# A change to a kernel

A Trainium2 kernel in Tile. Each change is traced through the code before it is run; then its result is given, and at the end why.

## The inputs

From the reference program:

~~~python
kernel_name = 'mk_sandwich_d1_jaxref_r4_2899e7'
_drawn_inputs = setup_inputs
def setup_inputs(seed: int=0):
    np.random.seed(seed)
    _w = jnp.asarray
    def _L0_attn_setup():
        import jax, jax.numpy as jnp
        import numpy as np
        B, S, DIM, HD = (64, 200, 256, 128)
        BASE = 10000.0
        def _rope(t, cos, sin):
            tr = t[..., 0::2]
            ti = t[..., 1::2]
            rr = tr * cos - ti * sin
            ri = tr * sin + ti * cos
            return jnp.stack([rr, ri], axis=-1).reshape(t.shape)
        key = jax.random.key(seed)
        ks = jax.random.split(key, 5)
        x = jax.random.normal(ks[0], (B, S, DIM), jnp.float32)
        si = DIM ** (-0.5)
        so = HD ** (-0.5)
        wq = jax.random.normal(ks[1], (HD, DIM), jnp.float32) * si
        wk = jax.random.normal(ks[2], (HD, DIM), jnp.float32) * si
        wv = jax.random.normal(ks[3], (HD, DIM), jnp.float32) * si
        wo = jax.random.normal(ks[4], (DIM, HD), jnp.float32) * so
        return {'x': x, 'wq': wq, 'wk': wk, 'wv': wv, 'wo': wo}
    _L0_attn_in = _L0_attn_setup()
    def _L0_ffn_setup():
        import jax, jax.numpy as jnp
        import numpy as np
        EPS = 1e-09
        RMS_EPS = 1e-06
        TOP_K = 2
        LOOPS = 2
        def _rmsnorm(x, w):
            var = jnp.mean(x * x, axis=-1, keepdims=True)
            return x * jax.lax.rsqrt(var + RMS_EPS) * w
        def _swiglu(x, w1, w3, w2):
            h = jax.nn.silu(x @ w1) * (x @ w3)
            return h @ w2
        key = jax.random.key(seed)
        ks = jax.random.split(key, 5)
        B, S, D, F, E = (4, 512, 256, 512, 8)
        z = jax.random.normal(ks[0], (B, S, D), dtype=jnp.float32)
        norm_w = jnp.ones((D,), dtype=jnp.float32)
        router_w = jax.random.normal(ks[1], (D, E), dtype=jnp.float32) * 0.02
        w1 = jax.random.normal(ks[2], (E, D, F), dtype=jnp.float32) * 0.02
        w3 = jax.random.normal(ks[3], (E, D, F), dtype=jnp.float32) * 0.02
        w2 = jax.random.normal(ks[4], (E, F, D), dtype=jnp.float32) * 0.02
        return {'z': z, 'norm_w': norm_w, 'router_w': router_w, 'w1': w1, 'w3': w3, 'w2': w2}
    _L0_ffn_in = _L0_ffn_setup()
    _d = {'L0_attn_x': _L0_attn_in['x'], 'L0_attn_wq': _L0_attn_in['wq'], 'L0_attn_wk': _L0_attn_in['wk'], 'L0_attn_wv': _L0_attn_in['wv'], 'L0_attn_wo': _L0_attn_in['wo'], 'L0_ffn_norm_w': _L0_ffn_in['norm_w'], 'L0_ffn_router_w': _L0_ffn_in['router_w'], 'L0_ffn_w1': _L0_ffn_in['w1'], 'L0_ffn_w3': _L0_ffn_in['w3'], 'L0_ffn_w2': _L0_ffn_in['w2']}
    _x0 = _d['L0_attn_x']
    _d['L0_attn_x'] = jax.random.normal(jax.random.fold_in(jax.random.key(seed), 1), (2, 2048, 256), dtype=_x0.dtype)
    del _x0
    return _d
def setup_inputs(seed=0):
    import zlib
    import numpy as np
    out = dict(_drawn_inputs(seed))
    spreads = {'L0_ffn_norm_w': (1.0, 0.6)}
    factors = {'L0_ffn_router_w': 4.253, 'L0_ffn_w1': 3.705, 'L0_ffn_w3': 3.655, 'L0_ffn_w2': 3.656}
    for name, (base, spread) in spreads.items():
        noise = np.random.default_rng([zlib.crc32(name.encode()), seed]).standard_normal(out[name].shape)
        drawn = base * np.exp(spread * noise) if base else spread * noise
        out[name] = jnp.asarray(drawn.astype(out[name].dtype))
    for name, factor in factors.items():
        out[name] = (out[name] * factor).astype(out[name].dtype)
    return out
~~~

## The kernel

This version passes the check below. Parts that the changes do not touch are left out, as marked.

~~~python
import itertools
import math
from contextlib import ExitStack
import concourse.bass as bass
import concourse.tile as tile
from concourse import mybir
from concourse._compat import with_exitstack
from concourse.masks import make_identity
F32 = mybir.dt.float32
I32 = mybir.dt.int32
BF16 = mybir.dt.bfloat16
AF = mybir.ActivationFunctionType
ALU = mybir.AluOpType
AX = mybir.AxisListType
PSUM = bass.MemoryType.PSUM
DRAM = bass.MemoryType.DRAM
P = 128
G = 4
LN_EPS = 1e-5
RMS_EPS = 1e-6
TOPK_EPS = 1e-9
LOOPS = 2
TOP_K = 2
# ... lines 24 to 40 left out
):
    nc = tc.nc
    ctx.enter_context(tc.manual_schedule())
    B, S, D = x.shape
    HD = wq.shape[0]
    E, _, F = w1.shape
    ND = D // P
    NF = F // P
    TB = G * P
    NT = S // P
    NBS = S // TB
    NB = B * NBS
    SCALE = 1.0 / math.sqrt(HD)
    T = B * NT
    NX = TOP_K * T + E - 1
    SPLIT = NT + 2
    GROUPS = ((0, SPLIT), (SPLIT, T))
    NM = max(t1 - t0 for t0, t1 in GROUPS)
    FULL = TOP_K * SPLIT
    WHOLE = FULL - (E - 1)
    Z = D + E
    WE = 2 * ND * F + NF * Z
    R = D + 1
# ... lines 64 to 66 left out
    left = dict(side="left")
    right = dict(side="right")
    const = ctx.enter_context(tc.tile_pool(name="const", bufs=1, **left))
    wpool = ctx.enter_context(tc.tile_pool(name="experts", bufs=1, **left))
    small = ctx.enter_context(tc.tile_pool(name="small", bufs=4, **left))
    dram = ctx.enter_context(tc.tile_pool(name="scratch", bufs=1, space=DRAM))
    bigs = [ctx.enter_context(ExitStack()) for _ in range(B)]
    x1d = [
        dram.tile([P, 2, D], F32, name=f"x1d{i}", tag=f"x1d{i}") for i in range(T // 2)
    ]
    given = [
        dram.tile([(NX + 2 * T) * P, Z if l < LOOPS - 1 else D], F32, name=f"given{l}", tag=f"given{l}")
        for l in range(LOOPS)
    ]
    zd = [dram.tile([T * P, R], F32, name=f"zd{l}", tag=f"zd{l}") for l in range(LOOPS)]
    def zrows(l, i):
        return zd[l][2 * i * P : 2 * (i + 1) * P, :].rearrange("(p t) d -> p t d", p=P)
    ident = const.tile([P, P], F32, name="ident")
    make_identity(nc, ident)
    neg_half = const.tile([P, NM], F32, name="neg_half")
    nc.gpsimd.memset(neg_half, -0.5)
    ones = const.tile([P, max(P, E * NM)], F32, name="ones")
    nc.gpsimd.memset(ones, 1.0)
    before = const.tile([P, P], F32, name="before")
    order = const.tile([P, E, 1], F32, name="order")
    index = const.tile([P, E], F32, name="index")
    spare = const.tile([P, NX], F32, name="spare")
    first_row = const.tile([P, NX], F32, name="first_row")
    column = const.tile([P, P], F32, name="column")
    low = const.tile([P, 1], F32, name="low")
    high = const.tile([P, TOP_K, T], F32, name="high")
# ... lines 98 to 110 left out
        def numbers(dst, **what):
            n = dst.shape[1]
            i = yw.rearrange("p t e -> p (t e)")[:, :n].bitcast(I32)
            k = [n for _, n in what["pattern"]]
            if len(k) == 3:
                nc.gpsimd.iota(
                    i.rearrange("p (a b c) -> p a b c", b=k[1], c=k[2]), **what
                )
            else:
                nc.gpsimd.iota(i, **what)
            nc.vector.tensor_copy(dst, i)
# ... lines 122 to 131 left out
    csum = const.tile([P, E], F32, name="csum")
    woT = const.tile([P, D + E], F32, name="woT")
    mvs = const.tile([P, 3, T, 2], F32, name="mvs")
    rds = const.tile([P, 4, T], F32, name="rds")
    gains = const.tile([P, LOOPS, TOP_K, T], F32, name="gains")
    yw = const.tile([P, T, E], F32, name="yw")
    xw = const.tile([P, T, E], F32, name="xw")
    raw = yw
    wr = const.tile([P, ND, E], F32, name="wr")
    nwp = const.tile([P, ND, 1], F32, name="nwp")
    wall = wpool.tile([P, E, WE], F32, name="wall")
    def rsqrt(dst, src, eps):
        n = dst.shape[1]
        v = small.tile([P, G], F32, tag="rs_v", name="rs_v")
        nc.vector.tensor_scalar_add(v[:, :n], src, eps)
        nc.gpsimd.tensor_tensor(dst, v[:, :n], neg_half[:, :n], ALU.pow)
    def ln_stats(src, n, kept=None):
        st = small.tile([P, G, 6], F32, tag="ln_st", name="ln_st")
        if kept is None:
            mv = small.tile([P, G, 2], F32, tag="ln_mv", name="ln_mv")
            rstd = small.tile([P, G], F32, tag="ln_rstd", name="ln_rstd")
# ... lines 153 to 161 left out
    def ln_bias(mv, rstd, n):
        nb = small.tile([P, G], F32, tag="ln_nb", name="ln_nb")
        nc.vector.scalar_tensor_tensor(
            nb[:, :n], mv[:, :n, 0], -1.0, rstd[:, :n], ALU.mult, ALU.mult
        )
        return nb
    def ln_apply(dst, src, mv, rstd, t):
        nc.vector.tensor_scalar(
            dst, src, mv[:, t, 0:1], rstd[:, t : t + 1], ALU.subtract, ALU.mult
        )
    def spread(dst, src, n):
        w = 32 * n
        for b in range(4):
            nc.sync.dma_start(
                out=dst[32 * b : 32 * (b + 1)],
                in_=src[w * b : w * (b + 1)].rearrange("(c q) f -> q c f", q=32),
            )
    def load_expert(e):
        a = ND * F
        spread(wall[:, e, :a].rearrange("p (c f) -> p c f", c=ND), w1[e], ND)
        spread(wall[:, e, a : 2 * a].rearrange("p (c f) -> p c f", c=ND), w3[e], ND)
        spread(wall[:, e, 2 * a :].rearrange("p (c d) -> p c d", c=NF)[:, :, :D], w2[e], NF)
    def scale_expert(e):
        a = ND * F
        w = wall[:, e, : 2 * a].rearrange("p (j c f) -> p j c f", j=2, c=ND)
        for c in range(ND):
            nc.gpsimd.tensor_scalar_mul(w[:, :, c, :], w[:, :, c, :], nwp[:, c, :])
            yield
    def load_blocks(dst, rows, i, n, engines=(nc.sync,) * 4):
        w = D // 4
        return [
            engines[b].dma_start(
                out=dst[32 * b : 32 * (b + 1), :].rearrange("t (a d) -> t a d", d=w),
                in_=rows[i * P : (i + n) * P, b * w : (b + 1) * w].rearrange(
                    "(a t) d -> t a d", t=32
                ),
            )
            for b in range(4)
        ]
    def turn_blocks(dst, src):
        n = dst.shape[1]
        nc.vector.transpose(
            out=dst.rearrange("p c (a t) -> p a c t", t=32),
            in_=src.rearrange("p (a c d) -> p a c d", a=4, c=n),
        )
    SLOT, HALF = 16, 8
    STEP = 4
    bulk = nc.gpsimd
    sent = [[] for _ in range(LOOPS)]
    class Turn:
        def __init__(self, loop, g, other=None):
            self.loop, self.g, self.other = loop, g, other
            self.t0, t1 = GROUPS[g]
            self.n = t1 - self.t0
            self.ts = slice(self.t0, t1)
            self.token = self.to = None
            self.lo, self.hi = (0, FULL + E - 1) if g == 0 else (WHOLE, NX)
        def rows_(self, l):
            z = fp.tile([P, NM, Z], F32, tag="z", name="z", bufs=1)
            self.z, self.spare = z[:, : self.n, :], z[:, self.n :, :D]
            self.loaded, self.of_loop = 0, l
        def load(self):
            i = self.loaded
            if 2 * i < self.n:
                bulk.dma_start(
                    out=self.z[:, 2 * i : 2 * i + 2, :D],
                    in_=zrows(self.of_loop, self.t0 // 2 + i)[:, :, :D],
                )
                self.loaded += 1
        def load_given(self, loop, i, engine, y=None):
            w = given[loop].shape[1]
            if y is None:
                y = fp.tile([P, 4, Z], F32, tag="given", name="given", bufs=4)[:, :, :w]
            r = NX * P + 4 * P * (self.t0 // 2 + i)
            rows = given[loop][r : r + 4 * P, :].rearrange("(p a) d -> p a d", p=P)
            parts = [(y, rows)]
            if isinstance(y, list):
                parts = [(part, rows[:, 2 * t : 2 * t + 2, :]) for t, part in enumerate(y)]
            for part, of in parts:
                j = engine.dma_start(out=part, in_=of)
                tc.declare_no_dep(
                    j.ins,
                    group=f"sent{loop}",
                    keep=[k.ins for k in sent[loop][: self.hi]],
                    reason="rows of the other group",
                )
                tc.add_to_no_dep_group(f"taken{loop}", j.ins)
            return y
        def gain(self, loop, i, k, t):
            t += self.t0 + 2 * i
            return gains[:, loop, k, t : t + 1]
        def add_first(self, loop, i, y):
            w = y.shape[2]
            for t in range(2):
                z = self.z[:, 2 * i + t, :w]
                second = y[:, 2 * t + 1, :]
                nc.scalar.mul(second, second, self.gain(loop, i, 1, t))
                nc.vector.scalar_tensor_tensor(
                    z, y[:, 2 * t, :], self.gain(loop, i, 0, t), z, ALU.mult, ALU.add
                )
        def add_second(self, i, y):
            z = self.z[:, 2 * i : 2 * i + 2, : y.shape[2]]
            nc.gpsimd.tensor_tensor(
                z, z, y.rearrange("p (t k) d -> p t k d", k=2)[:, :, 1, :], ALU.add
            )
        def first_logits(self):
            n, ts = self.n, self.ts
            full = [P, n, E]
            def col(a):
                return a.rearrange("p (t o) -> p t o", o=1).to_broadcast(full)
            def one(tag):
                return rpool.tile([P, NM], F32, tag=tag, name=tag)[:, :n]
            def by_token(tag):
                t = rpool.tile([P, E, NM], F32, tag=tag, name=tag)
                return t.rearrange("p e t -> p (e t)")[:, : n * E].rearrange(
                    "p (t e) -> p t e", e=E
                )
# ... lines 279 to 304 left out
        def logits(self):
# ... lines 306 to 311 left out
            ms = rpool.tile([P, NM], F32, tag="fl_sd", name="ms")[:, :n]
            rms = rpool.tile([P, NM], F32, tag="fl_sh", name="rms")[:, :n]
            lg = self.lg.rearrange("p e t -> p t e")
            done, part = 0, None
            for i in range(n // 2 + 4):
# ... lines 317 to 336 left out
                if 0 <= i - 2 < n // 2:
                    for t in range(2 * i - 4, 2 * i - 2):
                        sq = rpool.tile([P, D], F32, tag="sq", name="sq")
# ... lines 340 to 346 left out
                yield 10 if i < n // 2 else 6
            assert part is None and not y
        def store(self, i):
            bulk.dma_start(
                out=zrows(self.loop, self.t0 // 2 + i), in_=self.z[:, 2 * i : 2 * i + 2, :R]
            )
        def tile_(self, tag):
            return rpool.tile([P, E, NM], F32, tag=tag, name=tag)[:, :, : self.n]
        def first_of_largest(self, s, tag):
            full = [P, E, self.n]
            m = rpool.tile([P, 1, NM], F32, tag=f"{tag}_m", name=f"{tag}_m")[:, :, : self.n]
            km = rpool.tile([P, 1, NM], F32, tag="km", name="km")[:, :, : self.n]
# ... lines 359 to 367 left out
        def route(self, pool, tag):
# ... lines 369 to 372 left out
            m = rpool.tile([P, 1, NM], F32, tag="lgm", name="lgm")[:, :, :n]
# ... lines 374 to 380 left out
            yield 4
            m1, oh1 = yield from self.first_of_largest(s, "t1")
            s2 = self.tile_("sco2")
            nc.vector.scalar_tensor_tensor(s2, oh1, -2.0, s, ALU.mult, ALU.add)
            m2, oh2 = yield from self.first_of_largest(s2, "t2")
            ch = rpool.tile([P, E * NM], F32, tag="ch", name="ch")[:, : E * n]
            nc.vector.tensor_add(ch.rearrange("p (e t) -> p e t", e=E), oh1, oh2)
            den = rpool.tile([P, 1, NM], F32, tag="den", name="den")[:, :, :n]
# ... lines 389 to 396 left out
            yield 8
            pc = pool.tile([P, 2, E * NM], F32, tag=tag, name="pc")[:, :, : E * n]
# ... lines 399 to 401 left out
            cumf = rpool.tile([P, E * NM], F32, tag="cum", name="cum")[:, : E * n]
# ... lines 403 to 406 left out
            posf = rpool.tile([P, E * NM], F32, tag="pos", name="pos")[:, : E * n]
# ... lines 408 to 411 left out
            def small_(tag):
                return rpool.tile([P, E, 1], F32, tag=tag, name=tag)
# ... lines 414 to 417 left out
            yield 3
            more, tiles = self.tile_("sco2"), small_("tiles")
            end, off, thr, to = small_("end"), small_("off"), small_("thr"), small_("to")
            rest = small_("rest")
            steps = (
                first_row[:, :n].rearrange("p (o t) -> p o t", o=1).to_broadcast(full)
            )
            if self.g == 0:
                nc.vector.tensor_scalar_add(rest, num, -float(P))
                nc.vector.tensor_tensor(more, rest.to_broadcast(full), steps, ALU.is_ge)
            else:
                nc.vector.scalar_tensor_tensor(
                    rest, num, -float(P), self.other.over, ALU.add, ALU.add
                )
                nc.vector.tensor_tensor(more, rest.to_broadcast(full), steps, ALU.is_gt)
            nc.vector.tensor_reduce(tiles[:, :, 0], more, AX.X, ALU.add)
            nc.vector.tensor_tensor_scan(
                end[:, :, 0], ones[:, :E], tiles[:, :, 0], 0.0, ALU.mult, ALU.add
            )
            yield 4
            if self.g == 0:
                self.over, self.shared = small_("over"), small_("shared")
                nc.vector.scalar_tensor_tensor(
                    self.over, tiles, -float(P), num, ALU.mult, ALU.add
                )
                nc.vector.tensor_scalar_add(
                    self.shared[:, :, 0], index, end[:, E - 1 :, 0]
                )
                nc.vector.tensor_tensor(off, end, tiles, ALU.subtract)
                nc.vector.scalar_tensor_tensor(
                    off, off, float(P), first, ALU.mult, ALU.subtract
# ... lines 449 to 473 left out
            both = [
                rpool.tile([P, TOP_K, NM], t, tag=tag, name=tag)[:, :, :n]
# ... lines 476 to 488 left out
        def tables(self):
            w = self.hi - self.lo
            where = first_row[:, self.lo : self.hi]
            def row(tag):
                return rpool.tile([P, NX - WHOLE + 1], F32, tag=tag, name=tag)[:, :w]
            past = rpool.tile([P, NX - WHOLE + 1, E], F32, tag="past", name="past")[:, :w]
# ... lines 495 to 525 left out
            self.expert = rpool.tile([P, w], I32, tag=f"expert{self.g}", name="expert")
            nc.vector.tensor_copy(self.expert, clip)
            yield
        def lists(self, pool, tag, keep):
# ... lines 530 to 533 left out
            self.acc = rpool.tile([P, 2, wide], F32, tag=f"list{self.g}", name="list")[:, :, :w]
# ... lines 535 to 537 left out
            for h in range(parts + (3 if keep else 2)):
                if keep and h - 3 == parts - 1:
                    nc.vector.tensor_copy(self.acc, ps)
                i = h - 2
                if 0 <= i < parts:
                    rows, numbers, c = made.pop(i)
                    if not keep or i == 0:
                        ps = pool.tile([P, 2, wide], F32, tag=tag, name="ps_l")[:, :, :w]
                    pairs = [(k, j) for k in range(TOP_K) for j in range(c)]
                    for k, j in pairs:
                        nc.tensor.matmul(
                            ps,
                            lhsT=rows[:, k, j, :],
                            rhs=numbers[:, k, j],
                            start=((k, j) == pairs[0] and (not keep or i == 0)),
                            stop=((k, j) == pairs[-1] and (not keep or i == parts - 1)),
                        )
                    if not keep:
                        yield STEP
                        if i == 0:
                            nc.vector.tensor_copy(self.acc, ps)
                        else:
                            nc.vector.tensor_add(self.acc, self.acc, ps)
                if h < parts:
                    t = h * C
                    c = min(C, n - t)
                    rows = rpool.tile([P, TOP_K, C, P], BF16, tag="rows", name="rows", bufs=3)
                    numbers = rpool.tile(
                        [P, TOP_K, C, 2, wide], BF16, tag="numbers", name="numbers", bufs=3
                    )[:, :, :, :, :w]
                    def spread_(a, size):
                        return (
                            a[:, :, t : t + c]
                            .rearrange("p k (t o) -> p k t o", o=1)
                            .to_broadcast([P, TOP_K, c, size])
                        )
                    def same(a):
                        return a.rearrange("p (k t s) -> p k t s", k=1, t=1).to_broadcast(
                            [P, TOP_K, c, a.shape[1]]
                        )
# ... lines 578 to 580 left out
                    one, two = (numbers[:, :, :c, v, :] for v in range(2))
                    nc.vector.tensor_tensor(one, spread_(self.at, w), same(tiles), ALU.is_equal)
                    nc.vector.tensor_tensor(
                        two, one, spread_(high[:, :, self.ts], w), ALU.mult
                    )
                    nc.vector.tensor_scalar_mul(one, one, low)
                    made[h] = rows, numbers, c
                    next(tables, None)
                    yield 8 if keep else STEP
                else:
# ... lines 591 to 600 left out
            def row(tag, kind=F32):
                return rpool.tile([P, NX - WHOLE], kind, tag=tag, name=tag)[:, :m]
# ... lines 603 to 607 left out
            nc.vector.tensor_single_scalar(some, acc[:, 0, :], 0.0, ALU.is_gt)
            self.token, part, of = (row(tag, I32) for tag in (f"token{self.g}", "part", "of"))
            nc.vector.tensor_copy(self.token, more)
            nc.vector.tensor_scalar(
                part, self.token, P - 1, 2, ALU.bitwise_and, ALU.logical_shift_left
            )
            nc.vector.tensor_scalar(
                of, self.token, 7, 3, ALU.logical_shift_right, ALU.bitwise_and
            )
            yield 5
            nc.vector.tensor_tensor(part, part, of, ALU.bitwise_or)
            nc.vector.tensor_single_scalar(
                self.token, self.token, 4 * P * (T // 2 - 1), ALU.bitwise_and
            )
            nc.vector.tensor_tensor(self.token, self.token, part, ALU.bitwise_or)
            nc.vector.tensor_copy(number, self.token)
            nc.vector.tensor_single_scalar(
# ... lines 625 to 635 left out
        def before(self, pool, tag, keep=True):
            self.lg = rpool.tile([P, E, NM], F32, tag="lg", name="lg")[:, :, : self.n]
            if self.loop == 0:
                yield from self.first_logits()
            else:
                yield from self.logits()
# ... lines 642 to 665 left out
        def load_x1(self, i, x1=None):
            if x1 is None:
                x1 = fp.tile([P, 2, D], F32, tag="x1", name="x1", bufs=3)
            bulk.dma_start(out=x1, in_=x1d[self.t0 // 2 + i])
            return x1
        def fetch(self, loop, cost):
            self.rows_(loop)
            for _ in range(self.n // 2):
                self.load()
                yield cost
# ... lines 676 to 698 left out
        def ready(self):
            yield from self.fetch(self.loop, 5)
            self.x1, self.diagonals = [], []
            for i in range(self.n // 2):
# ... lines 703 to 706 left out
                else:
                    while loaded < NJ:
                        yield HALF
                    x1 = spool.tile([P, 2, R], F32, tag="xg", name="x1_g", bufs=2)[:, :, :D]
                self.x1.append(self.load_x1(i, x1))
                for t in (2 * i, 2 * i + 1):
                    if t < 9:
                        d = (
                            rpool.tile([P, 3, P], F32, tag="rows", name="diagonal", bufs=3)
# ... lines 716 to 719 left out
                    else:
                        d = (
                            rpool.tile([P, 2, P], F32, tag="numbers", name="diagonal_n", bufs=3)
# ... lines 723 to 729 left out
        def last(self):
# ... lines 731 to 735 left out
            for i, (pool, tag, bufs) in enumerate(banks):
                sums.append(pool.tile([P, 2, D], F32, tag=tag, name="sum", bufs=bufs))
# ... lines 738 to 745 left out
            for i in range(n):
                if i < 4:
                    part = None
                elif i < 6:
                    part = fp.tile([P, 4, D], F32, tag="gb", name="given_b", bufs=2)
                else:
                    part = [
                        fp.tile([P, 2, D], F32, tag="g", name="given_g", bufs=2)
                        for _ in range(2)
                    ]
                part = self.load_given(self.loop, i, engines[i % 2], part)
                if i < 6:
                    part = [part[:, :2, :], part[:, 2:, :]]
                y.append(part)
            def weigh(i):
                for t in range(2):
                    second = y[i][t][:, 1, :]
                    nc.scalar.mul(second, second, self.gain(self.loop, i, 1, t))
# ... lines 764 to 766 left out
            for i in range(n + 3):
# ... lines 768 to 779 left out
                for end in ends[max(i - 3, 0) : i + 1][::-1]:
                    next(end, None)
    turns = []
    for loop in range(LOOPS):
        first = Turn(loop, 0)
        turns.append((first, Turn(loop, 1, first)))
    A = ND * F
    AHEAD = 4
    KEEP = 6
    GATHER = 8
    TURN = 2
    BACK = 4
    LAG = 5
    class Job:
        def __init__(self, loop, i):
            self.loop, self.i = loop, i
            self.turn = turns[loop][0 if i < WHOLE else 1]
            self.first = self.second = None
        def row(self, table):
            i = self.i - self.turn.lo
            return table[:, i : i + 1]
        def gather(self):
            k = self.i % 2
            if k == 0:
                self.xg = spool.tile([P, 2, R], F32, tag="xg", name="xg", bufs=2)
            else:
                self.xg = self.before.xg
            i = nc.gpsimd.indirect_dma_start(
                out=self.xg[:, k, :],
                out_offset=None,
                in_=zd[self.loop][: (SPLIT if self.i < WHOLE else T) * P, :],
                in_offset=bass.IndirectOffsetOnAxis(ap=self.row(self.turn.token), axis=0),
            )
            nc.gpsimd.memset(small.tile([1, 1], F32, tag="gap", name="gap"), 0.0)
        def keep(self, other):
            n = 1 if other is None else 2
            self.xs = dram.tile([P, 2, R], F32, tag="xs", name="xs", bufs=4)
            nc.sync.dma_start(out=self.xs[:, :n, :], in_=self.xg[:, :n, :])
        def load(self, other):
            n = 1 if other is None else 2
            xb = spool.tile([P, 2, D], F32, tag="xb", name="xb", bufs=3)
            rms = spool.tile([P, 2, 1], F32, tag="rms", name="rms", bufs=8)
# ... lines 822 to 832 left out
        def turned(self):
            self.xT = fp.tile([P, ND, P], F32, tag="xT", name="xT", bufs=3)
            turn_blocks(self.xT, self.xb)
        def hidden(self):
            self.e = nc.tensor.value_load(
                self.row(self.turn.expert)[0:1], min_val=0, max_val=E - 1
            )
            p1 = ps_h.tile([P, F], F32, tag="p1", name="p1", bufs=2)
            p3 = ps_h.tile([P, F], F32, tag="p3", name="p3", bufs=3)
            for j, ps in enumerate((p1, p3)):
                for c in range(ND):
                    o = j * A + c * F
                    nc.tensor.matmul(
                        ps,
                        lhsT=self.xT[:, c, :],
                        rhs=wall[:, bass.ds(self.e, 1), o : o + F].rearrange("p o f -> p (o f)"),
                        start=(c == 0),
                        stop=(c == ND - 1),
                    )
            self.a = fp.tile([P, F], F32, tag="a", name="a")
            nc.scalar.activation(self.a, p1, AF.Silu, scale=self.rms)
            self.p3 = p3
        def gate(self):
            g = fp.tile([P, F], F32, tag="g", name="g")
            nc.vector.tensor_tensor(g, self.a, self.p3, ALU.mult)
            if self.second is None:
                gd = self.first.gd
            else:
                gd = self.gd = dram.tile([2 * P, F], F32, tag="gd", name="gd", bufs=5)
            nc.sync.dma_start(out=gd[:P] if self.second is not None else gd[P:], in_=g)
        def hidden_back(self):
            gb = fp.tile([P, 2, F], F32, tag="gb", name="gb")
            w = F // 4
            for b in range(4):
                nc.sync.dma_start(
                    out=gb[32 * b : 32 * (b + 1)].rearrange("t k (a d) -> t (k a) d", d=w),
                    in_=self.gd[:, b * w : (b + 1) * w].rearrange("(a t) d -> t a d", t=32),
                )
            self.gb, self.second.gb = gb[:, 0, :], gb[:, 1, :]
        def turn_hidden(self):
            self.gT = fp.tile([P, NF, P], F32, tag="gT", name="gT", bufs=3)
            turn_blocks(self.gT, self.gb)
        def mix(self):
            py = ps_y.tile([P, Z], F32, tag="y", name="py")
# ... lines 877 to 887 left out
        def give(self):
            w = self.py.shape[1]
            y = fp.tile([P, Z], F32, tag="y", name="y", bufs=3)[:, :w]
            nc.scalar.mul(y, self.py, self.rms)
            i = nc.gpsimd.indirect_dma_start(
                out=given[self.loop],
                out_offset=bass.IndirectOffsetOnAxis(ap=self.row(self.turn.to), axis=0),
                in_=y,
                in_offset=None,
            )
            nc.gpsimd.memset(small.tile([1, 1], F32, tag="gap", name="gap"), 0.0)
            for other in (f"sent{self.loop}", f"taken{self.loop}"):
                tc.declare_no_dep(i.ins, group=other, reason="other rows")
            tc.add_to_no_dep_group(f"sent{self.loop}", i.ins)
            sent[self.loop].append(i)
    jobs = [Job(l, i) for l in range(LOOPS) for i in range(NX)]
    NJ = len(jobs)
# ... lines 905 to 909 left out
    def pair(m):
        return (jobs[m], jobs[m + 1]) if jobs[m].i + 1 < NX else (jobs[m], None)
    def fetch_rows(m, rest=()):
        nonlocal gathered, kept, loaded
        def load():
            nonlocal loaded
            if loaded < kept:
                one, other = pair(loaded)
                one.load(other)
                loaded += 1 if other is None else 2
        def keep():
            nonlocal kept
            one, other = pair(kept)
            n = 1 if other is None else 2
            if gathered >= kept + n:
                one.keep(other)
                kept += n
        def gather():
            nonlocal gathered
            held = sum(jobs[i].i % 2 == 0 for i in range(loaded, gathered))
            if jobs[gathered].turn.to is not None and (jobs[gathered].i % 2 or held < 2):
                jobs[gathered].gather()
                gathered += 1
        if loaded <= min(m + AHEAD, NJ - 1):
            load()
        if kept <= min(m + KEEP, NJ - 1):
            keep()
        for _ in range(2):
            if gathered <= min(m + GATHER, NJ - 1):
                gather()
        if loaded <= min(m + TURN + 1, NJ - 1):
            while jobs[loaded].turn.to is None or jobs[min(loaded + 1, NJ - 1)].turn.to is None:
                next(rest)
            while loaded <= min(m + TURN + 1, NJ - 1):
                gather()
                keep()
                load()
    loaded = 0
    hold = [
        bigs[b].enter_context(tc.tile_pool(name=f"seq{b}", bufs=1, **(left if b else right)))
# ... lines 950 to 953 left out
    with tc.tile_pool(name="proj1", bufs=1, **left) as p1, tc.tile_pool(
        name="proj", bufs=2, **left
    ) as pp, tc.tile_pool(name="proj_t", bufs=3, space=PSUM) as ps_t, tc.tile_pool(
        name="proj_m", bufs=4, space=PSUM
    ) as ps_m:
        warm = p1.tile([P, 1], F32, name="warm")
        nc.scalar.activation(warm, neg_half[:, :1], AF.Exp)
        wqkvT = p1.tile([P, ND, 3 * HD + E], F32, name="wqkvT")
        wn = pp.tile([P, 3, D], F32, tag="qk", name="wn")
# ... lines 963 to 965 left out
        def load_x(n):
            if n < NB:
                t = pp.tile([P, G, D], F32, tag="x", name="x", bufs=3)
                nc.sync.dma_start(out=t, in_=xb[n])
                xs.append(t)
        load_x(0)
        rwn = p1.tile([P, ND, E], F32, name="rwn")
        nwc = p1.tile([P, ND, 1], F32, name="nwc")
# ... lines 974 to 976 left out
        won = p1.tile([P, ND, HD], F32, name="won")
        nc.scalar.dma_start(out=won, in_=wo.rearrange("(c p) h -> p c h", p=P))
        cs = p1.tile([P, NT, HD // 2], F32, name="cs")
        sn = p1.tile([P, NT, HD // 2], F32, name="sn")
# ... lines 981 to 988 left out
        def stats(n, t):
            ti = n * G + t
            st = small.tile([P, G, 6], F32, tag="ln_st", name="ln_st")
            nc.vector.bn_stats(st[:, t, :], xs[n][:, t, :])
            nc.vector.bn_aggr(mvs[:, 0, ti, :], st[:, t, :])
            if t == G - 1:
                mv = mvs[:, 0, n * G : (n + 1) * G, :]
                rstd = rds[:, 0, n * G : (n + 1) * G]
                rsqrt(rstd, mv[:, :, 1], LN_EPS)
                held[n, "nb"] = rstd, ln_bias(mv, rstd, G)
        def apply(n):
            rstd, nb = held.pop((n, "nb"))
            h = pp.tile([P, G, D], F32, tag="h", name="h", bufs=1)
            for t in range(G):
                nc.scalar.activation(
                    h[:, t, :],
                    xs[n][:, t, :],
                    AF.Identity,
                    bias=nb[:, t : t + 1],
                    scale=rstd[:, t : t + 1],
                )
            held[n, "h"] = h
        def turn_h(n):
            h = held.pop((n, "h"))
            hT = pp.tile([P, ND, TB], F32, tag="hT", name="hT")
            for c in range(ND):
                tp = ps_t.tile([P, G, P], F32, tag="tp", name="tp_h")
                for t in range(G):
                    nc.tensor.transpose(tp[:, t, :], h[:, t, c * P : (c + 1) * P], ident)
                nc.scalar.copy(hT[:, c, :].rearrange("p (t s) -> p t s", t=G), tp)
            held[n, "hT"] = hT
        def project(n, t):
            b, g = divmod(n, NBS)
            if t == 0:
                if g == 0:
                    qkT.append(hold[b].tile([P, 2, S], F32, tag="qkT", name="qkT"))
                    vn.append(hold[b].tile([P, NT, HD + E], F32, tag="v", name="v"))
                held[n, "qk"] = pp.tile([P, G, 2, HD], F32, tag="qk", name="qk")
            hT, qk = held[n, "hT"], held[n, "qk"]
            ti = g * G + t
            pm = ps_m.tile([P, 3 * HD + E], F32, tag="pm", name="pm")
# ... lines 1030 to 1038 left out
            tc_ = pp.tile([P, 2, HD // 2, 2], F32, tag="rc", name="rc")
            ts_ = pp.tile([P, 2, HD // 2, 2], F32, tag="rs", name="rs")
# ... lines 1041 to 1055 left out
        def turn_qk(n):
            b, g = divmod(n, NBS)
            qk = held.pop((n, "qk"))
            for j in range(2):
                tp = ps_t.tile([P, G, P], F32, tag="tp", name="tp_qk")
                for t in range(G):
                    nc.tensor.transpose(tp[:, t, :], qk[:, t, j, :], ident)
                nc.scalar.copy(
                    qkT[b][:, j, g * TB : (g + 1) * TB].rearrange("p (t s) -> p t s", t=G), tp
                )
# ... lines 1066 to 1068 left out
        for c in range(ND):
            tp = ps_t.tile([P, 3, P], F32, tag="tp", name="tp_w")
# ... lines 1071 to 1078 left out
        for n in range(NB):
# ... lines 1080 to 1090 left out
            if n == 0:
                tp = ps_t.tile([P, ND, P], F32, tag="tp", name="tp_wo")
# ... lines 1093 to 1095 left out
                tp = ps_t.tile([P, 2, E], F32, tag="tp", name="tp_wr")
# ... lines 1097 to 1109 left out
    KC = 512
    NKC = S // KC
    QG = 2
    NP = B * NT // QG
    ROUTED = SPLIT // QG
    NS = NT // 2
    LEAD = NS + 1
    with tc.tile_pool(name="prob", bufs=9, **left) as pprob, tc.tile_pool(
        name="probT", bufs=4, **left
    ) as ppt, tc.tile_pool(name="att", bufs=2, **left) as pa, tc.tile_pool(
        name="att_s", bufs=NKC + 1, space=PSUM
    ) as ps_s, tc.tile_pool(name="att_t", bufs=2, space=PSUM) as ps_t, tc.tile_pool(
        name="att_o", bufs=1, space=PSUM
    ) as ps_o:
        sc, nms, s4s, prs, pts, pos, ys = {}, {}, {}, {}, {}, {}, {}
        pw = bigs[0].enter_context(tc.tile_pool(name="turned", bufs=1, **right))
        def extend(e):
            wb = pw.tile([P, NF, D], F32, tag="wb", name="wb")
            load_blocks(wb.rearrange("p a d -> p (a d)"), w2[e], 0, NF)
            yield
            wT = pw.tile([P, ND, NF, 4, 32], F32, tag="wT", name="wT")
# ... lines 1131 to 1136 left out
            ps = ps_t.tile([P, NF, E], F32, tag="tp", name="tp_e")
# ... lines 1138 to 1152 left out
        def score(u):
            t, c = divmod(u, NKC)
            b, qi = divmod(t, NT)
            if c == 0:
                nms[t] = small.tile([P, NKC], F32, tag="m4", name="m4")
            sc[u] = ps_s.tile([P, KC], F32, tag="sc", name="sc")
# ... lines 1159 to 1166 left out
            if c == NKC - 1:
                nm = small.tile([P, 1], F32, tag="nm", name="nm")
# ... lines 1169 to 1171 left out
        def exponents(u):
            t, c = divmod(u, NKC)
            if c == 0:
                s4s[t] = small.tile([P, NKC], F32, tag="s4", name="s4", bufs=6)
            prs[u] = pprob.tile([P, KC], F32, tag="pr", name="pr")
# ... lines 1177 to 1184 left out
        def transposes(p, g):
            tp = ps_t.tile([P, 2, QG, P], F32, tag="tp", name="tp_p")
# ... lines 1187 to 1191 left out
            pts[p, g] = ppt.tile([P, 2, QG * P], F32, tag="pt", name="pt")
# ... lines 1193 to 1197 left out
        def values(p, g):
            if g == 0:
                pos[p] = ps_o.tile([P, QG * P], F32, tag="po", name="po")
            pt = pts.pop((p, g))
            for j in range(2):
                nc.tensor.matmul(
                    pos[p],
                    lhsT=vn[p * QG // NT][:, 2 * g + j, :HD],
                    rhs=pt[:, j, :],
                    start=(g == 0 and j == 0),
                    stop=(g == NS - 1 and j == 1),
                )
        def leave(p):
            q0 = p * QG
            late = p == NP - 1
            oT = (
                rpool.tile([P, QG * P], F32, tag="sq", name="oT_l")
                if late
                else pa.tile([P, QG * P], F32, tag="oT", name="oT", bufs=1)
            )
            nc.scalar.copy(oT, pos.pop(p))
            rs = small.tile([P, QG], F32, tag="rsum", name="rsum")
# ... lines 1220 to 1223 left out
            if late:
                xr = fp.tile([P, QG, D], F32, tag="x1", name="xr_l", bufs=3)
                y = fp.tile([P, 4, Z], F32, tag="given", name="y_l", bufs=4)[:, :QG, :]
            else:
                xr = pa.tile([P, QG, D], F32, tag="xr", name="xr", bufs=1)
                y = pa.tile([P, QG, Z], F32, tag="y", name="y")
            nc.sync.dma_start(out=xr, in_=x2[p])
            for i in range(QG):
                py = (
                    ps_y.tile([P, Z], F32, tag="y", name="py_l")
                    if late
                    else ps_o.tile([P, Z], F32, tag="po", name="py")
# ... lines 1236 to 1251 left out
            st = small.tile([P, QG, 6], F32, tag="ln_st", name="ln_st")
# ... lines 1253 to 1256 left out
            two = small.tile([P, 2, QG], F32, tag="two", name="two")
# ... lines 1258 to 1271 left out
        WHEN = {3: (0, 1), 4: (2, 3), 5: (4,), 6: (5,), 7: (6,)}
# ... lines 1273 to 1277 left out
        for u in range(NS * NP + LEAD + 1):
# ... lines 1279 to 1283 left out
            for gen in list(leaving):
                if next(gen, True):
                    leaving.remove(gen)
            if (p, a) >= (ROUTED + 1, 1):
                credit = min(credit, 0) + STEP
                while credit > 0:
                    took = next(first, None)
                    if took is None:
                        break
# ... lines 1293 to 1298 left out
            if a == 0 and 0 < p <= NP:
                values(p - 1, NS - 1)
                leaving.append(leave(p - 1))
                next(leaving[-1])
                if p == NP // B:
                    bigs[0].close()
                    rpool = ctx.enter_context(tc.tile_pool(name="route", bufs=1, **right))
                    spool = ctx.enter_context(tc.tile_pool(name="rows", bufs=2, **right))
# ... lines 1307 to 1311 left out
            if a == NS - 3 and -1 <= p < E - 1:
                extending = extend(p + 1)
                next(extending)
            elif 0 <= p < E and a < NS - 3:
                next(extending)
            if a == 2 and 0 <= p - 1 < E:
                scaling = scale_expert(p - 1)
                next(scaling)
            elif a == 5 and 0 <= p - 1 < E:
                next(scaling)
        assert len(leaving) == 1 and next(first, None) is None and next(ahead, None) is None
    bigs[1].close()
    fp = ctx.enter_context(tc.tile_pool(name="ffn", bufs=2, **right))
    ps_h = ctx.enter_context(tc.tile_pool(name="ffn_h", bufs=3, space=PSUM))
    ps_y = ctx.enter_context(tc.tile_pool(name="ffn_y", bufs=2, space=PSUM))
    ps_r = ctx.enter_context(tc.tile_pool(name="ffn_r", bufs=1, space=PSUM))
    credit = 0
    def advance(beside, size):
        nonlocal credit
        credit = min(credit, 0) + size
        while credit > 0:
            credit -= next(beside, credit)
    def slot(m, beside, size):
        if m % 2 == 1 and 0 <= m - 3 < NJ:
            jobs[m - 3].hidden_back()
        if 0 <= m - 1 < NJ:
            jobs[m - 1].gate()
        if 0 <= m - BACK < NJ:
            jobs[m - BACK].turn_hidden()
        if 0 <= m - LAG - 1:
            jobs[m - LAG - 1].give()
        fetch_rows(m, beside)
        if m + TURN < NJ:
            jobs[m + TURN].turned()
        advance(beside, size / 2)
        if m < NJ:
            jobs[m].hidden()
        if 0 <= m - LAG < NJ:
            jobs[m - LAG].mix()
        advance(beside, size / 2)
    (a0, b0), (a1, b1) = turns
    begin = LAG + 2
    plan = {
        0: (itertools.chain((6 for _ in leaving[0]), b0.before(ps_r, "r")), 11),
        WHOLE - 8: (a1.fetch(0, 24), SLOT),
        a0.hi - 1 + begin: (a1.before(ps_r, "r"), 18),
        NX - 3: (b1.fetch(0, SLOT), SLOT),
        NX - 1 + begin: (b1.before(ps_r, "r"), SLOT),
        NX + a1.hi - 1 + begin - a1.n: (a1.fetch(1, SLOT), SLOT),
        NX + a1.hi - 1 + begin: (itertools.chain(a1.finish(), b1.ready()), SLOT),
    }
    beside, size = iter(()), SLOT
    for m in range(TURN):
        jobs[m].turned()
    for m in range(NJ + LAG + 1):
        if m in plan:
            assert next(beside, None) is None, m
            beside, size = plan[m]
        slot(m, beside, size)
    for _ in beside:
        pass
    b1.last()
def _rope_tables(seq, hd):
    import numpy as np
    inv_freq = np.float32(1.0) / np.float32(10000.0) ** (
        np.arange(0, hd, 2, dtype=np.float32) / np.float32(hd)
    )
    ang = np.zeros((seq, hd // 2), np.float32)
    ang[1:] = np.arange(seq - 1, dtype=np.float32)[:, None] * inv_freq[None, :]
    def by_tile(a):
        return np.ascontiguousarray(a.reshape(seq // P, P, hd // 2).transpose(1, 0, 2))
    return by_tile(np.cos(ang)), by_tile(np.sin(ang))
_INS = [
# ... lines 1385 to 1395 left out
def kernel(**inputs):
    import numpy as np
    import concourse.bacc as bacc
    from concourse.bass_utils import run_bass_kernel_spmd
    nc = bacc.Bacc("TRN2", target_bir_lowering=False, num_devices=1)
    arrays = {f"in_{name}": np.ascontiguousarray(inputs[name]) for name in _INS}
    _, seq, _ = inputs["L0_attn_x"].shape
    arrays["rope_cos"], arrays["rope_sin"] = _rope_tables(seq, inputs["L0_attn_wq"].shape[0])
    args = [
        nc.dram_tensor(name, a.shape, mybir.dt.from_np(a.dtype), kind="ExternalInput").ap()
        for name, a in arrays.items()
    ]
    args.append(
        nc.dram_tensor("out_0", inputs["L0_attn_x"].shape, F32, kind="ExternalOutput").ap()
# ... lines 1410 to 1415 left out
~~~

## The check

Each version is built for the chip and then run in the instruction-level simulator with its race detector on. The run must end, and the outputs must be finite and agree with the reference within bounds. A version can fail by a data race, a semaphore race, a deadlock, NaN or inf, wrong values, a read of memory that it has not written, or a refusal by the build. The simulator fills memory that was never written with NaN and refuses most reads of bytes that still belong to an earlier tile. Tile gives a tile its slot at its first write; tiles of one tag take their slots in the order in which the code first writes them, while other ready work may be reordered; a deadlock over slots is found when the kernel is built. The race detector takes semaphore waits and drains, with what follows from them, as order. Queue order serves between TensorE's matmuls and transposes, except in the row-tile case below; on another engine it does not order a compute instruction's write after an earlier compute instruction's read, whatever the distance. It also counts as data races, when nothing orders them, two engines on one PSUM bank and 32-partition quadrant, reads included; two matmuls from different row tiles of one tiling mode into one bank and quadrant; and two Pool instructions in which different Q7 cores both read or both write the same 16 partitions, the cores being counted from each operand's start partition. A wait on an engine's compute instruction covers its earlier compute instructions. Most reads of SBUF or PSUM bytes last written under another tensor's name are refused, padding included.

## Change 1, to the kernel above

~~~diff
--- before.py
+++ after.py
@@ -394,7 +394,7 @@
                 nc.vector.tensor_mul(
                     gains[:, self.loop, k, self.ts], m[:, 0, :], den[:, 0, :]
                 )
-            yield 8
+            yield 14
             pc = pool.tile([P, 2, E * NM], F32, tag=tag, name="pc")[:, :, : E * n]
             nc.tensor.matmul(pc[:, 0, :], lhsT=before, rhs=ch, start=True, stop=True)
             nc.tensor.matmul(pc[:, 1, :], lhsT=ones[:, :P], rhs=ch, start=True, stop=True)
@@ -586,7 +586,7 @@
                     nc.vector.tensor_scalar_mul(one, one, low)
                     made[h] = rows, numbers, c
                     next(tables, None)
-                    yield 8 if keep else STEP
+                    yield STEP if not keep else SLOT if h == 1 else 8
                 else:
                     yield 6
             for _ in tables:
@@ -831,7 +831,7 @@
             for k, job in enumerate((self, other)[:n]):
                 job.xb, job.rms = xb[:, k, :], rms[:, k, :]
         def turned(self):
-            self.xT = fp.tile([P, ND, P], F32, tag="xT", name="xT", bufs=3)
+            self.xT = tp.tile([P, ND, P], F32, tag="xT", name="xT", bufs=3)
             turn_blocks(self.xT, self.xb)
         def hidden(self):
             self.e = nc.tensor.value_load(
@@ -849,11 +849,11 @@
                         start=(c == 0),
                         stop=(c == ND - 1),
                     )
-            self.a = fp.tile([P, F], F32, tag="a", name="a")
+            self.a = tp.tile([P, F], F32, tag="a", name="a")
             nc.scalar.activation(self.a, p1, AF.Silu, scale=self.rms)
             self.p3 = p3
         def gate(self):
-            g = fp.tile([P, F], F32, tag="g", name="g")
+            g = tp.tile([P, F], F32, tag="g", name="g")
             nc.vector.tensor_tensor(g, self.a, self.p3, ALU.mult)
             if self.second is None:
                 gd = self.first.gd
@@ -861,7 +861,7 @@
                 gd = self.gd = dram.tile([2 * P, F], F32, tag="gd", name="gd", bufs=5)
             nc.sync.dma_start(out=gd[:P] if self.second is not None else gd[P:], in_=g)
         def hidden_back(self):
-            gb = fp.tile([P, 2, F], F32, tag="gb", name="gb")
+            gb = tp.tile([P, 2, F], F32, tag="gb", name="gb")
             w = F // 4
             for b in range(4):
                 nc.sync.dma_start(
@@ -887,7 +887,7 @@
             self.py = py[:, :w]
         def give(self):
             w = self.py.shape[1]
-            y = fp.tile([P, Z], F32, tag="y", name="y", bufs=3)[:, :w]
+            y = tp.tile([P, Z], F32, tag="y", name="y", bufs=3)[:, :w]
             nc.scalar.mul(y, self.py, self.rms)
             i = nc.gpsimd.indirect_dma_start(
                 out=given[self.loop],
@@ -939,7 +939,7 @@
                 gather()
         if loaded <= min(m + TURN + 1, NJ - 1):
             while jobs[loaded].turn.to is None or jobs[min(loaded + 1, NJ - 1)].turn.to is None:
-                next(rest)
+                print('FORCED',m); next(rest)
             while loaded <= min(m + TURN + 1, NJ - 1):
                 gather()
                 keep()
@@ -1322,6 +1322,7 @@
         assert len(leaving) == 1 and next(first, None) is None and next(ahead, None) is None
     bigs[1].close()
     fp = ctx.enter_context(tc.tile_pool(name="ffn", bufs=2, **right))
+    tp = ctx.enter_context(tc.tile_pool(name="tiles", bufs=2, **right))
     ps_h = ctx.enter_context(tc.tile_pool(name="ffn_h", bufs=3, space=PSUM))
     ps_y = ctx.enter_context(tc.tile_pool(name="ffn_y", bufs=2, space=PSUM))
     ps_r = ctx.enter_context(tc.tile_pool(name="ffn_r", bufs=1, space=PSUM))
@@ -1366,7 +1367,11 @@
     for m in range(NJ + LAG + 1):
         if m in plan:
             assert next(beside, None) is None, m
-            beside, size = plan[m]
+            beside, size = plan[m]; print('begin',m)
+            def wrap(g,m0):
+                yield from g
+                print('END of',m0,'at',m)
+            beside=wrap(beside,m)
         slot(m, beside, size)
     for _ in beside:
         pass
~~~

### Trace

1. Hunks in the diff's order.
 - `route`: `yield 8` becomes `yield 14`. Only a credit number changes.
 - `lists`: `yield 8 if keep else STEP` becomes `yield STEP if not keep else SLOT if h == 1 else 8`. Credit only.
 - `turned`: tag "xT", [P, 2, 128] F32, 3 buffers, moves from pool `fp` to `tp`.
 - `hidden`: tag "a", [P, 512], 2 buffers, moves.
 - `gate`: tag "g", [P, 512], 2 buffers, moves.
 - `hidden_back`: tag "gb", [P, 2, 512], 2 buffers, moves.
 - `give`: tag "y", [P, 264], 3 buffers, moves.
 - `fetch_rows`: a print before `next(rest)`.
 - A new pool "tiles" on the right side, bound to `tp`, opened after `fp`.
 - The main loop: `beside` is wrapped in a generator that prints when it ends.

2. The credit hunks. `advance` does `credit -= next(beside, credit)` while credit is positive. The conditional parses as STEP (4) without keep, SLOT (16) at h == 1 with keep, and 8 otherwise. This changes how many generator steps fall in each slot, so instructions are issued at other places but in the same order within the generator. Can it break an assertion? `assert next(beside, None) is None, m` demands that each plan entry has ended by the next start. The two larger yields add 6, plus 8 on a keep list of two or more trips, so less than one slot's worth of the 18 or 16 credit. Whether there is slack cannot be summed, since `before` is partly left out. The question stays open at low weight.

3. The wrapper. Is `wrap(beside, m)` evaluated before `beside` is rebound? The argument is evaluated at the call, so `g` is the plan's own generator. `yield from g` passes every value on. `m0` is bound and `m` is read late, which only changes the printed number. `next(beside, None)` on an ended wrapper returns None. `next(rest)` in `fetch_rows` receives the wrapped generator and advances the same stream. This closes at `slot(m, beside, size)`, which gets the wrapper.

4. The name `tp`. Earlier the kernel body binds `tp` to PSUM tiles, as in `tp = ps_t.tile([P, 3, P], F32, tag="tp", name="tp_w")`. Could a Job method see such a tile? `turned`, `hidden`, `gate`, `hidden_back` and `give` close over the kernel's variable and read it at call time. The printed calls are `jobs[m].turned()` in `range(TURN)` and those in `slot`, all after `tp = ctx.enter_context(...)`. `turn_h`, `turn_qk` and `transposes` make their own local `tp`. The printed code closes this.

5. Lifetimes of moved tiles. Each tag keeps its buffer count, and every writer is the same as before: `turn_blocks` for xT, the activation for a, the `tensor_tensor` for g, four DMAs over all 128 partitions for gb, `nc.scalar.mul` for y. `mix` still reads `gT`, which stays in `fp`. No operand changes its engine or memory class.

6. Which of the moved tags does `fp` still hold? `last` writes `part = fp.tile([P, 4, D], F32, tag="gb", name="given_b", bufs=2)` and `fp.tile([P, 2, D], F32, tag="g", name="given_g", bufs=2)`. Before the change these borrowed the slots of `gate` and `hidden_back`. Now `fp` keeps gb (4·256·4 = 4096 bytes, twice) and g (2·256·4 = 2048, twice) for `last` alone, and `tp` has equal slots of its own. Both pools live until `ctx` ends. Growth per partition: 8192 + 4096 = 12288 bytes. For xT, a and y the move is neutral as far as printed lines show. Does 12 KiB more fit?

7. Constants for the sum. S = 2048, B = 2, D = 256, HD = 128, E = 8, F = 512. NT = 16, T = 32, NX = 71, SPLIT = 18, NM = 18, FULL = 36, WHOLE = 29, Z = 264, R = 257. WE = 2·2·512 + 4·264 = 3104. The Trainium skill (SBUF) gives 224 KiB active per partition on trn2 less 16 KiB of DMA scratch: about 208 KiB.

8. Left side, printed tiles only, padded to 32 bytes. `wall`: 8·3104·4 = 99328. `const`: ident 512, neg_half 96, ones 576, before 512, order 32, index 32, spare 288, first_row 288, column 512, low 32, high 256, csum 32, woT 1056, mvs 768, rds 512, gains 512, yw 1024, xw 1024, wr 64, nwp 32: 8160. `small`: nine tags at 4·32 (rs_v, ln_mv, ln_rstd, ln_nb, m4, nm, rsum, two, gap) 1152, ln_st 384, s4 192: 1728. Left total 109216.

9. Right side before the change. `spool`: xg 2·2080 = 4160, xb 3·2048 = 6144, rms 8·32 = 256: 10560. `fp`: z 18·264·4 = 19008, given 4·4224 = 16896, x1 6144, xT 3072, a 4096, g 4096, gb 8192, gT 6144, y 3168: 70816. With the left side: 109216 + 10560 + 70816 = 190592.

10. `rpool`, printed tags only. rows at least 3·1536 (from `diagonal`) = 4608; numbers at least 3·1024 (from `diagonal_n`) = 3072; sq 1024; past 43·8·4 = 1376; lg, sco2, ch, cum, pos 5·576 = 2880; fl_sd, fl_sh, t1_m, t2_m, km, lgm, den 7·96 = 672; expert0/1 384; token0/1, part, of 768; eight [P, 8, 1] tags 256; two of the tags of `both` 320. Sum 15360. The two list tags come on top, with a width partly left out (about 700).

11. Totals. Before: 190592 + 15360 = 205952, which leaves about 6,900 bytes for the unprinted tags and agrees with a passing build. After: 205952 + 12288 = 218240, above about 212,800 by about 5,400 bytes even without the lists and the left-out tags. The earlier pools in `bigs` are closed by then and were not counted; `wall`, `const`, `rpool`, `spool`, `fp` and `tp` all remain open together. Unseen tiles only add to the excess.

12. Weighing. The prints, the wrapper and the name `tp` close. The credit change leaves a small doubt about an assertion. The doubled "g" and "gb" tags put the pools over the partition's space on every schedule, which the build meets before anything runs. The forecast is a refusal for lack of SBUF space.

Verdict before the run: the build refuses it (chance of passing: 5 in 100).

### Result

The version was refused by the build.

~~~text
ValueError: Not enough space for pool "tiles" with 22.09375 kb per partition, max_allocated=0 in MemoryType.SB. There was 12.21875 kb per partition left
  Pool allocated at kernel.py:1325
  line 1417, in kernel: attn_moe_kernel(tc, *args)
~~~

## Trying a fix

Step 6 found it: `last` keeps "g" and "gb" in `fp`, 4096 + 8192 bytes (12 KiB). Pool "tiles" needs 22.09375 KiB (22624 bytes: xT, a, g, gb, y) where 12.21875 are left. Pointing `last` at `tp` shares those slots again and covers the missing 9.875.

~~~diff
--- before.py
+++ after.py
@@ -748,8 +748,8 @@
                     part = None
                 elif i < 6:
-                    part = fp.tile([P, 4, D], F32, tag="gb", name="given_b", bufs=2)
+                    part = tp.tile([P, 4, D], F32, tag="gb", name="given_b", bufs=2)
                 else:
                     part = [
-                        fp.tile([P, 2, D], F32, tag="g", name="given_g", bufs=2)
+                        tp.tile([P, 2, D], F32, tag="g", name="given_g", bufs=2)
                         for _ in range(2)
                     ]
~~~

`fp` gives back 12 KiB and `tp` does not grow, as both borrowed tiles are no larger than its slots. That leaves 24.21875 KiB for 22.09375, so 2.125 stay free. `last` shares the slots of `gate` and `hidden_back` as in the passing kernel. The message's size already counts "y" of `give`, so tracing got past that call. The remaining risks are the moved credit and a left-out line of `last` that binds `tp`. Chance of passing: 83 in 100.

The patched version passed the check.

The run confirms that the shortage came from the two tags reserved twice. The new yields, prints and wrapper pass along with it, though none was tested alone; the patched version was not run on a chip. The patch cures the fault. It gives up only separate slots for `last`, which again shares those of `gate` and `hidden_back`. Moving those two methods back to `fp` should also fit, but would undo part of the change.

## Why change 1 failed

Slot sharing goes by tag within one pool: a tag in two pools that are open together is reserved in both, whether or not its uses fall at different times. This comes from Tile's rules, and the limit from the message. In the passing kernel all these calls named one pool, so the late tiles of `last` cost no space beyond the slots that the jobs had already claimed.

On a chip. The build refuses this version, so no program exists and nothing reaches a chip.

The trace in hindsight. The forecast was right. Step 6 decided it by finding the doubled tags, and step 11 carried it to the limit. Its excess of about 5,400 bytes was a lower bound; the true shortage was 10112. Step 2 is false in "less than one slot's worth of the 18 or 16 credit": plan entry 0 runs `b0.before` at size 11, and the added 6 + 8 = 14 exceeds it. The patched version keeps the new yields, the prints and the wrapper and passes, which settles that doubt and bears out step 3. Step 4 is borne out too: the size in the message counts the tags of all five moved methods, so each of them had reached the new pool through `tp`. Step 10 rested partly on left-out lines, openly so.

To carry over. When tiles move to a new pool, search the old pool for every other use of the same tags: a use left behind keeps its slots reserved there, so add the old pool's remainder and the new pool's total against the space left.
